# A change to a kernel

A Trainium2 kernel in raw Bass. Each change is traced through the code before it is run; then its result is given, and at the end why.

## The inputs

The reference program's inputs, by name, type and shape:

~~~text
x: float32 [64, 128, 128]
ctx_1024: float32 [64, 120, 128]
L0_attn_sink_bias: float32 []
L0_attn_Wq: float32 [128, 128]
L0_attn_bq: float32 [128]
L0_attn_Wk: float32 [32, 128]
L0_attn_bk: float32 [32]
L0_attn_Wv: float32 [32, 128]
L0_attn_bv: float32 [32]
L0_attn_Wo: float32 [128, 128]
L0_attn_bo: float32 [128]
L0_xattn_wq: float32 [128, 128]
L0_xattn_bq: float32 [128]
L0_xattn_wk: float32 [128, 128]
L0_xattn_bk: float32 [128]
L0_xattn_wv: float32 [128, 128]
L0_xattn_bv: float32 [128]
L0_xattn_wo: float32 [128, 128]
L0_xattn_bo: float32 [128]
L0_ffn_router_w: float32 [16, 128]
L0_ffn_gate_up_w: float32 [16, 128, 256]
L0_ffn_down_w: float32 [16, 128, 128]
L0_ffn_shared_gate_w: float32 [256, 128]
L0_ffn_shared_up_w: float32 [256, 128]
L0_ffn_shared_down_w: float32 [128, 256]
~~~

## The kernel

This version passes the check below. Parts that the changes do not touch are left out, as marked.

~~~python
from contextlib import ExitStack
import numpy as np
import concourse.bass as bass
from concourse import mybir
F32 = mybir.dt.float32
F16 = mybir.dt.float16
BF16 = mybir.dt.bfloat16
U32 = mybir.dt.uint32
I32 = mybir.dt.int32
ALU = mybir.AluOpType
ACT = mybir.ActivationFunctionType
AX = mybir.AxisListType
TILES, P, D = 64, 128, 128
SK = 120
H, KV, HD = 8, 2, 16
WIN = 32
XH, XD = 16, 8
E, EH = 16, 128
SH = 256
EPS = 1e-5
FP16_MIN = -65504.0
REGION = TILES * P + P
DUMMY = E * REGION
BLOCKS = (2 * TILES * P + E * (P - 1)) // P + 1
PAIRS = BLOCKS // 2
SPARE = BLOCKS - 2 * TILES
ROWS = DUMMY + SPARE * P
W = D + 1
TOKENS = TILES * P
RING = 8
GRING = 4
SKEW = {"ln1": -2, "sproj": -1, "self": 0, "ln2": 0, "xproj": 1, "cross": 2, "xout": 3, "ln3": 3, "ffn": 4}
FIRST_STEP, LAST_STEP = -2, TILES + 3
AHEAD = 4
CONSTANTS = 14
EARLY = 6
LOOP_FROM, LOOP_TO = 5, TILES - 2
PACKS = {
    "first": (("ident", P), ("small", 64), ("bq", 1), ("bk", 1), ("xbq", 1), ("xbk", 1), ("sink", 1), ("bv", KV * HD), ("bo", D), ("wq", P), ("wk", P), ("wv", KV * HD)),
    "second": (("wo", D), ("xbv", D), ("xbo", D), ("xwq", D), ("xwk", D), ("xwv", D), ("xwo", D), ("router", E)),
    "third": (("shared", 2 * SH), ("shared_down", 2 * D)),
}
def constants():
    p = np.arange(P)
    band = (p[None, :] <= p[:, None]) & (p[None, :] > p[:, None] - WIN)
    small = np.zeros((P, 64), np.float32)
    small[:, 0:2] = 2 * p[:, None] + np.arange(2)
    small[:, 42] = np.where(p < TILES, p * P, 2 * TOKENS)
    small[:, 38:42] = (p[:, None] % 64 // HD) == np.arange(4)
    small[:, 2:6] = (p[:, None] % 32 // XD) == np.arange(4)
    small[:, 6:22] = np.arange(E)
    small[:, 22:38] = np.arange(E) * REGION
    return {
        "c_band": np.concatenate([np.eye(P), np.where(band, 0.0, FP16_MIN)], 1).astype(np.float16),
        "c_tri": np.concatenate([p[:, None] < p[None, :], np.ones((P, P))], 1).astype(np.float16),
        "small": small, "ident": np.eye(P, dtype=np.float32),
        "c_dest": (2 * (np.arange(TILES)[None, :, None] * P + p[:, None, None]) + np.arange(2)).astype(np.uint32),
        "c_fill": np.concatenate([np.zeros(((E + SPARE) * P, D)), 2 * TOKENS + np.arange((E + SPARE) * P)[:, None]], 1).astype(np.uint32),
    }
def decoder_program(nc, A, out):
    sent = nc.dram_tensor("sent_rows", [ROWS, W], F32, kind="Internal").ap()
    made = nc.dram_tensor("made_rows", [2 * TOKENS + (E + SPARE) * P, D], F32, kind="Internal").ap()
    with ExitStack() as ctx:
        def sb(name, shape, dt=F32):
            return ctx.enter_context(nc.sbuf_tensor(name, shape, dt))
        def sem(name):
            return ctx.enter_context(nc.semaphore(name))
        X = sb("X", [P, TILES, D])
        ctx_now = sb("ctx_now", [SK, D])
        packs_sb = {name: sb("pack_" + name, [P, sum(n for _, n in parts)]) for name, parts in PACKS.items()}
# ... lines 71 to 76 left out
        w_sq, w_sk, w_sv, w_so, w_xq, w_xk, w_xv, w_xo = (part[n] for n in "wq wk wv wo xwq xwk xwv xwo".split())
        w_router, w_shared, ident, small = part["router"], part["shared"], part["ident"], part["small"]
        w_sdown = part["shared_down"].rearrange("p (c d) -> p c d", c=2)
        b_q, b_k, bx_q, bx_k, sink, b_v, b_o, bx_v, bx_o = (part[n] for n in "bq bk xbq xbk sink bv bo xbv xbo".split())
        b_q4 = sb("b_q4", [P, 1])
        w_up = sb("w_up", [P, E, 2 * EH])
        w_down = sb("w_down", [P, E, D])
        band = sb("band", [P, 2, P], F16); tri = sb("tri", [P, 2, P], F16)
        half_s, half_x, iota_e, base0 = small[:, 38:42], small[:, 2:6], small[:, 6:22], small[:, 22:38]
        block_no, step_no = small[:, 0:2], small[:, 42:43]
        minus_half = sb("minus_half", [P, 1])
        dest = sb("dest", [P, TILES, 2], U32)
        bk_half = sb("bk_half", [P, 4]); bxk_half = sb("bxk_half", [P, 4]); minus_sink = sb("minus_sink", [P, 1])
        ones_s = sb("ones_s", [P, 2, 32]); ones_x = sb("ones_x", [P, 4, 32])
        stats = {n: sb(f"stats_{n}", [P, 6]) for n in ("ln1", "ln2", "ln3")}
        mv = {n: sb(f"mv_{n}", [P, 2]) for n in ("ln1", "ln2", "ln3")}
        var = {n: sb(f"var_{n}", [P, 1]) for n in ("ln1", "ln2", "ln3")}
        rstd = {n: sb(f"rstd_{n}", [P, 1]) for n in ("ln1", "ln2", "ln3")}
        xn = {n: sb(f"xn_{n}", [P, D]) for n in ("ln1", "ln2", "ln3")}
        shift = {n: sb(f"shift_{n}", [P, 1]) for n in ("ln1", "ln2", "ln3")}
        rows_sent = sb("rows_sent", [P, 2, W])
        xT_s = sb("xT_s", [P, P]); q_s = sb("q_s", [P, P]); k_s = sb("k_s", [P, 4, P])
        v_s = sb("v_s", [P, KV, 2, 32])
        rowmax = sb("rowmax", [P, H]); nmax_s = sb("nmax_s", [P, H]); esink = sb("esink", [P, H, HD]); z_s = sb("z_s", [P, H, P]); e_s = sb("e_s", [P, H, P])
        rden_s = sb("rden_s", [P, P]); oT_s = sb("oT_s", [P, P]); xb_s = sb("xb_s", [P, D])
        xcT = sb("xcT", [P, P + SK]); q_x = sb("q_x", [P, P]); k_x = sb("k_x", [P, 4, SK])
        v_x = sb("v_x", [P, 4, 4, 32])
        max_x = sb("max_x", [P, XH]); z_x = sb("z_x", [P, XH, SK]); e_x = sb("e_x", [P, XH, P])
        rden_x = sb("rden_x", [P, P]); oT_x = sb("oT_x", [P, P]); xb_x = sb("xb_x", [P, D])
        xT_f = sb("xT_f", [P, P]); th_f = sb("th_f", [P, SH]); g_f = sb("g_f", [P, SH]); h_f = sb("h_f", [P, SH]); hT_f = sb("hT_f", [P, 2, P])
# ... lines 107 to 109 left out
        GATE = sb("GATE", [P, TILES, 2])
# ... lines 111 to 118 left out
        PS = ctx.enter_context(nc.psum_tensor("PS", [P, 8, 512], F32))
        SC = [PS[:, 0:2, :], PS[:, 2:4, :]]
        TR = [PS[:, 4, :], PS[:, 5, :]]
        M0, M1, M2, M3 = (PS[:, b, :] for b in (6, 7, 2, 3))
# ... lines 123 to 131 left out
        S = {n: sem(n) for n in names}
# ... lines 133 to 140 left out
        def entry(row, j):
            return table[0:1, row, j:j + 1] if isinstance(j, int) else table[0:1, row, bass.ds(j, 1)]
        def steps_of(eng, body):
            for i in range(FIRST_STEP, LOOP_FROM):
                body(i)
            with eng.Fori(LOOP_FROM, LOOP_TO) as i:
                body(i)
            for i in range(LOOP_TO, LAST_STEP + 1):
                body(i)
        def runs(stage, i):
            return not isinstance(i, int) or 0 <= i - SKEW[stage] < TILES
        def done(stage, i):
            n = i - SKEW[stage] + 1
            return max(0, min(TILES, n)) if isinstance(i, int) else n
        def before(stage, i):
            return done(stage, i - 1)
        def wait(eng, name, n, per=1):
            if isinstance(n, int) and n <= 0:
                return
            eng.wait_ge(S[name], n * per if per != 1 else n)
        def tile(buf, stage, i):
            t = i - SKEW[stage]
            return buf[:, t, :] if isinstance(t, int) else buf[:, bass.ds(t, 1), :].rearrange("p a d -> p (a d)")
        def passed(eng):
            eng.sem_inc(S["passed"], 1)
        def met(eng):
            eng.wait_ge(S["s_const"], CONSTANTS)
        def wait_part(eng, name, n, parts, c):
            eng.wait_ge(S[name], n * parts - (parts - 1 - c))
        def pairs_of(eng, body):
            for j in range(2 * RING):
                body(j, j % RING)
            with eng.Fori(2, PAIRS // RING) as r:
                for u in range(RING):
                    body(r * RING + u, u)
            for j in range(PAIRS, PAIRS + 3):
                body(j, j % RING)
        def own_block(v):
            a = v[0:SK]
            return bass.AP(tensor=a.tensor, offset=a.offset, ap=[[4 * 4 * 32, SK], [4 * 32, 4], [32 + XD, 4], [1, XD]])
        def fill_tail(eng, e):
            r = eng.value_load(tail[0:1, e:e + 1], min_val=0, max_val=DUMMY - P)
            eng.dma_start(sent[bass.ds(r, P), :], A["c_fill"][e * P:(e + 1) * P, :].bitcast(F32)).then_inc(S[f"tail{e // 2}"], 16)
        block = ctx.enter_context(nc.Block())
        @block.sync
        def _(sp):
            for dst, src in ((packs_sb["first"], A["first"]), (packs_sb["second"], A["second"])):
                sp.dma_start(dst[:], src).then_inc(S["w_early"], 16)
            for t in range(AHEAD):
                sp.dma_start(X[:, t, :], A["x"][t, :, :]).then_inc(S["x_in"], 16)
                sp.wait_ge(S["x_in"], t * 16 + 16)
            for dst, src in ((w_up, A["gate_up"].rearrange("e p n -> p e n")), (w_down, A["down"].rearrange("e p n -> p e n"))):
                sp.dma_start(dst[:], src).then_inc(S["w_late"], 16)
            sp.dma_start(ctx_now[:], A["ctx"][0, :, :]).then_inc(S["ctx_in"], 16)
            with sp.Fori(1, TILES - AHEAD + 1) as t:
                sp.dma_start(X[:, bass.ds(t + (AHEAD - 1), 1), :], A["x"][bass.ds(t + (AHEAD - 1), 1), :, :].rearrange("a p d -> p a d")).then_inc(S["x_in"], 16)
                sp.wait_ge(S["x_T_ps"], t)
                sp.dma_start(ctx_now[:], A["ctx"][bass.ds(t, 1), :, :].rearrange("a p d -> p (a d)")).then_inc(S["ctx_in"], 16)
                sp.wait_ge(S["x_in"], t * 16 + AHEAD * 16)
                passed(sp)
            for t in range(TILES - AHEAD + 1, TILES):
                sp.wait_ge(S["x_T_ps"], t)
                sp.dma_start(ctx_now[:], A["ctx"][t, :, :]).then_inc(S["ctx_in"], 16)
            for b in range(SPARE):
                sp.dma_start(sent[DUMMY + b * P:DUMMY + (b + 1) * P, :], A["c_fill"][(E + b) * P:(E + b + 1) * P, :].bitcast(F32)).then_inc(S["zeroed"], 16)
            sp.wait_ge(S["zeroed"], 16 * SPARE)
            sp.wait_ge(S["t_tail"], 1)
            for e in range(0, E // 2, 2):
                fill_tail(sp, e)
            sp.wait_ge(S["f_sent"], 32 * TILES)
            sp.wait_ge(S["t_table"], 1)
            def load(j, u):
                for a in range(2):
                    r = sp.value_load(entry(a, j), min_val=0, max_val=ROWS - P)
                    sp.dma_start(rows_in[:, u, a, :], sent[bass.ds(r, P), :]).then_inc(S[f"e_in{u}"], 16)
            for j in range(RING):
                if j < E // 2:
                    sp.wait_ge(S[f"tail{j}"], 32)
                load(j, j)
                if E // 2 + 2 * j < E:
                    fill_tail(sp, E // 2 + 2 * j)
            with sp.Fori(1, PAIRS // RING) as r:
                for u in range(RING):
                    sp.wait_ge(S[f"e_out{u}"], r * 32)
                    load(r * RING + u, u)
            for u in range(RING):
                sp.wait_ge(S[f"e_out{u}"], 32 * (PAIRS // RING))
            def fetch(n, u):
                src = made[n * 4 * P:(n + 1) * 4 * P, :] if isinstance(n, int) else made[bass.ds(n * (4 * P), 4 * P), :]
                sp.dma_start(back[:, u, :, :, :].rearrange("p t s d -> p t (s d)"), src.rearrange("(t p s) d -> p t (s d)", t=2, s=2)).then_inc(S[f"g_back{u}"], 16)
            for n in range(GRING):
                fetch(n, n)
            with sp.Fori(1, TILES // 2 // GRING) as r:
                for u in range(GRING):
                    sp.wait_ge(S["g_done"], r * (2 * GRING) + (2 * u + 2 - 2 * GRING))
                    fetch(r * GRING + u, u)
        @block.tensor
        def _(pe):
            pe.wait_ge(S["w_early"], 16 * EARLY)
            pe.wait_ge(S["w_half"], 1)
            def step(i):
                n_sp, n_s, n_xp, n_x, n_xo, n_f = (done(s, i) for s in ("sproj", "self", "xproj", "cross", "xout", "ffn"))
                b_sp, b_s, b_xp, b_x, b_xo, b_f = (before(s, i) for s in ("sproj", "self", "xproj", "cross", "xout", "ffn"))
                def read(*readers):
                    for name, n, per in readers[:1] if not isinstance(i, int) else readers:
                        wait(pe, name, n, per)
                def cross_scores(half):
                    for b in range(2):
                        g = 2 * half + b
                        mm = pe.matmul(SC[1 - half][:, b, 0:4 * SK], q_x[32 * g:32 * g + 32, :],
                                       k_x[32 * g:32 * g + 32, :, :].rearrange("p h k -> p (h k)"),
                                       start=True, stop=True, tile_position=(32 * g, 0))
                    mm.then_inc(S["x_sc"], 1)
                def cross_transposes(c):
                    wait_part(pe, "x_z", n_x, 2, c // 2)
                    if c < 2:
                        wait_part(pe, "s_e", n_s, 2, c) if runs("self", i) else wait(pe, "s_e", n_s, 2)
                        if isinstance(i, int):
                            wait(pe, "x_e", b_x, 4)
                    else:
                        wait_part(pe, "x_e", n_x, 4, c - 2)
                    for j in range(4):
                        mm = pe.transpose(TR[c % 2][0:SK, j * P:(j + 1) * P], z_x[:, 4 * c + j, :], ident[:])
                    mm.then_inc(S["x_tr"], 1)
                if runs("self", i):
                    wait(pe, "s_q", n_s)
                    wait(pe, "s_k", n_s)
                    read(("x_z", b_x, 2), ("s_z", b_s, 1))
                    for b in range(2):
                        pe.matmul(SC[0][:, b, :].rearrange("p (h k) -> p h k", k=P), band[:, 0, :],
                                  band[:, 1:2, :].to_broadcast([P, 4, P]), start=True, stop=False)
                        mm = pe.matmul(SC[0][:, b, :], q_s[64 * b:64 * b + 64, :], k_s[64 * b:64 * b + 64, :, :].rearrange("p h k -> p (h k)"),
                                       start=False, stop=True, tile_position=(64 * b, 0))
                    mm.then_inc(S["s_sc"], 1)
                if runs("ffn", i):
                    wait(pe, "ln3_x", n_f)
                    read(("s_done", b_s, 1), ("x_done", b_xo, 1), ("f_logit", b_f, 1))
                    pe.transpose(M0[:, 0:P], xn["ln3"][:], ident[:]).then_inc(S["f_xT_ps"], 1)
                if runs("cross", i):
                    wait(pe, "x_q", n_x)
# ... lines 281 to 284 left out
                if runs("ffn", i):
                    wait(pe, "f_xT", n_f)
                    pe.matmul(M0[:, 0:E], xT_f[:], w_router[:], start=True, stop=True).then_inc(S["f_lg_ps"], 1)
                    read(("f_done", b_f, 1))
                    pe.matmul(M1[:, :], xT_f[:], w_shared[:], start=True, stop=True).then_inc(S["f_gu_ps"], 1)
                if runs("xout", i):
                    wait(pe, "x_e", n_xo, 4)
                    wait(pe, "x_v", n_xo)
                    read(("f_logit", n_f, 1), ("s_done", b_s, 1), ("x_done", b_xo, 1))
                    for part, of in ((0, lambda g, hl: v_x[0:SK, g, hl, :]), (1, lambda g, hl: ones_x[0:SK, hl, :])):
                        for hl in range(4):
                            for g in range(4):
                                mm = pe.matmul(M0[32 * g:32 * g + 32, part * P:(part + 1) * P], of(g, hl), e_x[0:SK, 4 * g + hl, :],
                                               start=(hl == 0), stop=(hl == 3), tile_position=(0, 32 * g))
                    mm.then_inc(S["x_pv"], 1)
                if runs("cross", i):
                    read(("s_z", n_s, 1), ("x_z", b_x, 2))
                    cross_scores(1)
                if runs("self", i):
                    wait(pe, "s_z", n_s)
                    read(("x_e", b_x, 4), ("s_e", b_s, 2))
                    for c in range(2):
                        for j in range(4):
                            mm = pe.transpose(TR[c][:, j * P:(j + 1) * P], z_s[:, 4 * c + j, :], ident[:])
                        mm.then_inc(S["s_tr"], 1)
                if runs("cross", i):
                    wait_part(pe, "x_z", n_x, 2, 0)
                    pe.matmul(M3[0:SK, 0:P], xcT[:, P:P + SK], w_xv[:], start=True, stop=True).then_inc(S["x_v_ps"], 1)
                if runs("xproj", i):
                    wait(pe, "ln2_x", n_xp)
                    wait(pe, "ctx_in", n_xp, 16)
# ... lines 316 to 318 left out
                    pe.transpose(M2[:, 0:P], xn["ln2"][:], ident[:])
                    pe.transpose(M2[:, P:P + SK], ctx_now[:], ident[0:SK, 0:SK]).then_inc(S["x_T_ps"], 1)
                if runs("sproj", i):
                    wait(pe, "ln1_x", n_sp)
                    if isinstance(i, int):
                        wait(pe, "x_k", b_xp)
                        wait(pe, "s_k", b_sp)
                    pe.transpose(M2[:, 256:256 + P], xn["ln1"][:], ident[:]).then_inc(S["s_xT_ps"], 1)
                if runs("xout", i):
                    wait(pe, "x_oT", n_xo)
                    pe.matmul(M0[:, 0:D], oT_x[:], w_xo[:], start=True, stop=True).then_inc(S["x_out_ps"], 1)
                if runs("ffn", i):
                    wait(pe, "f_h", n_f)
                    for c in range(2):
                        mm = pe.transpose(M1[:, c * P:(c + 1) * P], h_f[:, c * P:(c + 1) * P], ident[:])
                    mm.then_inc(S["f_hT_ps"], 1)
                if runs("cross", i):
                    cross_transposes(0)
                    cross_transposes(1)
                if runs("xproj", i):
                    wait(pe, "x_T", n_xp)
                    wait(pe, "s_xT", n_sp)
                    pe.matmul(M2[:, 0:P], w_xq[:], xcT[:, 0:P], start=True, stop=True)
                    pe.matmul(M2[:, P:P + SK], w_xk[:], xcT[:, P:P + SK], start=True, stop=True).then_inc(S["x_qk_ps"], 1)
                if runs("sproj", i):
                    wait(pe, "s_xT", n_sp)
                    wait(pe, "x_T", n_xp)
                    pe.matmul(M2[:, 248:376], w_sq[:], xT_s[:], start=True, stop=True)
                    pe.matmul(M2[:, 376:504], w_sk[:], xT_s[:], start=True, stop=True).then_inc(S["s_qk_ps"], 1)
                if runs("ffn", i):
                    wait(pe, "f_hots", n_f)
                    read(("x_v", n_x, 1), ("s_v", n_s, 1), ("f_base", b_f, 1))
                    pe.matmul(M3[:, 0:E], tri[:, 0, :], hots[:], start=True, stop=True)
                    pe.matmul(M3[:, E:2 * E], tri[:, 1, :], hots[:], start=True, stop=True).then_inc(S["f_rank_ps"], 1)
                if runs("self", i):
                    wait(pe, "s_e", n_s, 2)
                    wait(pe, "s_esink", n_s)
                    wait(pe, "s_v", n_s)
                    read(("x_done", n_xo, 1), ("s_done", b_s, 1), ("f_logit", n_f, 1))
                    for hl in range(2):
                        for g in range(4):
                            pe.matmul(M0[32 * g:32 * g + 32, 0:P], v_s[:, g // 2, hl, :], e_s[:, 2 * g + hl, :],
                                      start=(hl == 0), stop=(hl == 1), tile_position=(0, 32 * g))
                    pe.matmul(M0[:, P:2 * P], esink[:].rearrange("p h d -> p (h d)"), ident[:],
                              start=True, stop=False)
                    for hl in range(2):
                        for g in range(4):
                            mm = pe.matmul(M0[32 * g:32 * g + 32, P:2 * P], ones_s[:, hl, :], e_s[:, 2 * g + hl, :],
                                           start=False, stop=(hl == 1), tile_position=(0, 32 * g))
                    mm.then_inc(S["s_pv"], 1)
                if runs("ffn", i):
                    wait(pe, "f_hT", n_f)
                    pe.matmul(M1[:, 0:D], hT_f[:, 0, :], w_sdown[:, 0, :], start=True, stop=False)
                    pe.matmul(M1[:, 0:D], hT_f[:, 1, :], w_sdown[:, 1, :], start=False, stop=True).then_inc(S["f_dn_ps"], 1)
                if runs("cross", i):
                    cross_transposes(2)
                    cross_transposes(3)
                if runs("sproj", i):
                    read(("f_base", n_f, 1), ("x_v", n_x, 1), ("s_v", b_sp, 1))
                    pe.matmul(M3[:, 0:KV * HD], xT_s[:], w_sv[:], start=True, stop=True).then_inc(S["s_v_ps"], 1)
                if runs("self", i):
                    wait(pe, "s_oT", n_s)
                    pe.matmul(M0[:, 0:D], oT_s[:], w_so[:], start=True, stop=True).then_inc(S["s_out_ps"], 1)
            steps_of(pe, step)
            pe.wait_ge(S["t_full"], 1)
            pe.matmul(M3[:, 0:E], tri[:, 1, :], full[:], start=True, stop=True).then_inc(S["t_blocks"], 1)
            pe.wait_ge(S["t_offsets"], 1)
            for r in range(3):
                mm = pe.transpose(M2[0:1, r * PAIRS:(r + 1) * PAIRS], off_f[0:PAIRS, r:r + 1], ident[0:PAIRS, 0:PAIRS])
            mm.then_inc(S["t_rows"], 1)
            XT, HT = PS[:, 0, :], PS[:, 1, :]
            Y = [PS[:, 4, :], PS[:, 7, :]]
            GU = [PS[:, 5, :], PS[:, 6, :]]
# ... lines 392 to 398 left out
            def look_up(j, u, ago):
                if isinstance(j, int) and not 0 <= j + ago < PAIRS:
                    return
                if u + ago not in expert_at:
                    both = pe.value_load(entry(2, j + ago), min_val=0, max_val=E * E - 1)
                    expert_at[u + ago] = [both % E, both // E]
            def pair(j, u):
# ... lines 406 to 420 left out
                if not static or 0 <= j < PAIRS:
# ... lines 422 to 428 left out
                    for a in range(2):
                        mm = pe.transpose(XT[:, a * P:(a + 1) * P], rows_in[:, u, a, 0:D], ident[:])
                    mm.then_inc(S["e_xT_ps"], 1)
                if not static or 0 <= j - 3 < PAIRS:
                    pe.wait_ge(S["e_hT"], j - 2)
                    if not static or j - 4 > 0:
                        pe.wait_ge(S["e_y"], j - 4)
                    for a in range(2):
                        mm = pe.matmul(Y[(u - 3) % 2][:, a * D:(a + 1) * D], hT_e[:, a, :], w_down[:].rearrange("p e n -> p (e n)")[:, bass.ds(expert_at[u - 3][a] * D, D)],
                                       start=True, stop=True)
                    mm.then_inc(S["e_y_ps"], 1)
                if not static or 0 <= j - 2 < PAIRS:
                    pe.wait_ge(S["e_h"], j - 1)
                    if not static or j - 2 > 0:
                        pe.wait_ge(S["e_hT"], j - 2)
                    for a in range(2):
                        mm = pe.transpose(HT[:, a * P:(a + 1) * P], h_e[:, (u - 2) % 2, a, :], ident[:])
                    mm.then_inc(S["e_hT_ps"], 1)
            pairs_of(pe, pair)
        @block.scalar
        def _(act):
            for dst, src in ((band, A["c_band"].rearrange("p (a b) -> p a b", a=2)), (packs_sb["third"], A["third"]),
                             (tri, A["c_tri"].rearrange("p (a b) -> p a b", a=2)), (dest, A["c_dest"])):
                act.dma_start(dst[:], src).then_inc(S["w_early"], 16)
            act.wait_ge(S["w_early"], 16 * EARLY)
            nc.scalar.mul(b_q4[:], b_q, 1.0 / HD ** 0.5).then_inc(S["b_ready"], 1)
            nc.scalar.mul(bk_half[:], half_s, b_k).then_inc(S["b_ready"], 1)
            nc.scalar.mul(bxk_half[:], half_x, bx_k).then_inc(S["b_ready"], 1)
            act.wait_ge(S["b_ready"], 3)
            def step(i):
                n_sp, n_s, n_xp, n_x, n_f = (done(s, i) for s in ("sproj", "self", "xproj", "cross", "ffn"))
                b_f = before("ffn", i)
                def normed(ln, ago, *waits):
                    wait(act, ln + "_shift", done(ln, i - ago))
                    for name, n, per in waits:
                        wait(act, name, n, per)
                    nc.scalar.activation(xn[ln][:, 0:D], tile(X, ln, i - ago), ACT.Identity, bias=shift[ln][:], scale=rstd[ln][:]).then_inc(S[ln + "_x"], 1)
                def cross_exp(c):
                    wait_part(act, "x_tr", n_x, 4, c)
                    nc.scalar.activation(e_x[0:SK, 4 * c:4 * c + 4, :], TR[c % 2][0:SK, :].rearrange("p (h q) -> p h q", q=P),
                                         ACT.Exp, scale=1.0 / XD ** 0.5).then_inc(S["x_e"], 1)
                if runs("ffn", i):
                    wait(act, "f_xT_ps", n_f)
                    wait(act, "f_gu_ps", b_f)
                    nc.scalar.copy(xT_f[:], M0[:, 0:P]).then_inc(S["f_xT"], 1)
                if runs("self", i):
                    wait(act, "s_max", n_s)
                    wait(act, "s_tr", before("self", i), 2)
                    for h in range(H):
                        z = nc.scalar.activation(z_s[:, h, :], SC[0][:, h // 4, (h % 4) * P:(h % 4 + 1) * P], ACT.Identity, bias=nmax_s[:, h:h + 1])
                    z.then_inc(S["s_z"], 1)
                if runs("ffn", i):
                    wait(act, "f_gu_ps", n_f)
                    wait(act, "f_g", b_f)
                    nc.scalar.activation(th_f[:], M1[:, 0:SH], ACT.Tanh, scale=0.5).then_inc(S["f_th"], 1)
                if runs("xproj", i):
                    normed("ln2", 1, ("x_T_ps", before("xproj", i), 1))
                if runs("self", i):
                    wait(act, "s_pv", before("self", i))
                    nc.scalar.activation(esink[:], nmax_s[:].rearrange("p (h a) -> p h a", a=1).to_broadcast([P, H, HD]), ACT.Exp, bias=sink).then_inc(S["s_esink"], 1)
                if runs("ffn", i):
                    wait(act, "f_top", n_f)
                    nc.scalar.activation(tile(GATE, "ffn", i), top[:, 0:2], ACT.Tanh, scale=0.5).then_inc(S["f_gate"], 1)
                if runs("self", i):
                    for c in range(2):
                        wait_part(act, "s_tr", n_s, 2, c)
                        nc.scalar.activation(e_s[:, 4 * c:4 * c + 4, :], TR[c].rearrange("p (h q) -> p h q", q=P), ACT.Exp).then_inc(S["s_e"], 1)
                if runs("xproj", i):
                    wait(act, "x_T_ps", n_xp)
                    wait(act, "s_xT_ps", n_sp)
                    wait(act, "x_v_ps", n_x)
                    nc.scalar.copy(xcT[:], M2[:, 0:P + SK]).then_inc(S["x_T"], 1)
                if runs("sproj", i):
                    wait(act, "s_xT_ps", n_sp)
                    wait(act, "x_T_ps", n_xp)
                    wait(act, "s_v_ps", before("sproj", i))
                    nc.scalar.copy(xT_s[:], M2[:, 256:256 + P]).then_inc(S["s_xT"], 1)
                if runs("ffn", i):
                    wait(act, "f_hT_ps", n_f)
                    wait(act, "f_dn_ps", b_f)
                    nc.scalar.copy(hT_f[:].rearrange("p c q -> p (c q)"), M1[:, 0:2 * P]).then_inc(S["f_hT"], 1)
                if runs("cross", i):
                    wait(act, "x_pv", before("cross", i))
                    cross_exp(0)
                    cross_exp(1)
                if runs("sproj", i):
                    wait(act, "s_qk_ps", n_sp)
                    wait(act, "x_qk_ps", n_xp)
                    wait(act, "s_sc", n_s)
                    nc.scalar.activation(q_s[:], M2[:, 248:376], ACT.Identity, bias=b_q4[:], scale=1.0 / HD ** 0.5).then_inc(S["s_q"], 1)
                    for h in range(4):
                        k = nc.scalar.activation(k_s[:, h, :], M2[:, 376:504], ACT.Identity, bias=bk_half[:, h:h + 1], scale=half_s[:, h:h + 1])
                    k.then_inc(S["s_k"], 1)
                if runs("xproj", i):
                    wait(act, "x_qk_ps", n_xp)
                    wait(act, "s_qk_ps", n_sp)
                    wait(act, "x_sc", n_x, 2)
                    nc.scalar.activation(q_x[:], M2[:, 0:P], ACT.Identity, bias=bx_q).then_inc(S["x_q"], 1)
                    for h in range(4):
                        k = nc.scalar.activation(k_x[:, h, :], M2[:, P:P + SK], ACT.Identity, bias=bxk_half[:, h:h + 1], scale=half_x[:, h:h + 1])
# ... lines 529 to 537 left out
            XT, HT = PS[:, 0, :], PS[:, 1, :]
            GU = [PS[:, 5, :], PS[:, 6, :]]
# ... lines 540 to 542 left out
            def pair(j, u):
# ... lines 544 to 554 left out
                if not static or 0 <= j - 2 < PAIRS:
                    act.wait_ge(S["e_hT_ps"], j - 1)
                    if not static or j - 2 > 0:
                        act.wait_ge(S["e_y_ps"], j - 2)
                    nc.scalar.copy(hT_e[:].rearrange("p a q -> p (a q)"), HT[:, 0:2 * P]).then_inc(S["e_hT"], 1)
            pairs_of(act, pair)
            with act.Fori(0, TILES // 2) as n:
# ... lines 562 to 565 left out
        def _(dve):
            nc.vector.memset(minus_half[:], -0.5).then_inc(S["s_const"], 1)
            nc.vector.memset(v_s[:], 0.0).then_inc(S["s_const"], 1)
            nc.vector.memset(v_x[:], 0.0).then_inc(S["s_const"], 1)
            nc.vector.memset(ones_s[:], 0.0).then_inc(S["s_const"], 1)
            nc.vector.memset(ones_x[:], 0.0).then_inc(S["s_const"], 1)
            nc.vector.memset(ends[:], 0.0).then_inc(S["s_const"], 1)
            dve.wait_ge(S["s_const"], 6)
            for hl in range(2):
                nc.vector.memset(ones_s[:, hl, hl * HD:(hl + 1) * HD], 1.0).then_inc(S["s_const"], 1)
            for hl in range(4):
                nc.vector.memset(ones_x[:, hl, hl * XD:(hl + 1) * XD], 1.0).then_inc(S["s_const"], 1)
            dve.wait_ge(S["w_early"], 16 * EARLY)
            nc.vector.tensor_copy(base[:], base0).then_inc(S["s_const"], 1)
            nc.vector.tensor_scalar(minus_sink[:], sink, -1.0, None, ALU.mult).then_inc(S["s_const"], 1)
            dve.wait_ge(S["s_const"], CONSTANTS)
            def statistics(ln, i, *waits):
                met(dve)
                for name, n, per in waits:
                    wait(dve, name, n, per)
                wait(dve, ln + "_mv", before(ln, i))
                nc.vector.bn_stats(stats[ln][:], tile(X, ln, i)).then_inc(S[ln + "_stats"], 1)
            def aggregate(ln, i):
                met(dve)
                wait(dve, ln + "_stats", done(ln, i))
                wait(dve, ln + "_x", before(ln, i))
                nc.vector.bn_aggr(mv[ln][:], stats[ln][:]).then_inc(S[ln + "_mv"], 1)
            def step(i):
                n_s, n_x, n_xo, n_f = (done(s, i) for s in ("self", "cross", "xout", "ffn"))
                b_f = before("ffn", i)
                def cross_max(half):
                    wait_part(dve, "x_sc", n_x, 2, half)
                    nc.vector.tensor_reduce(max_x[:, 8 * half:8 * half + 8], SC[1 - half][:, :, 0:4 * SK].rearrange("p b (h k) -> p b h k", k=SK),
                                            AX.X, ALU.max).then_inc(S["x_max"], 1)
                def cross_less(half):
                    part = slice(8 * half, 8 * half + 8)
                    wait_part(dve, "x_max", n_x, 2, half)
                    wait(dve, "x_tr", before("cross", i), 4)
                    nc.vector.tensor_tensor(z_x[:, part, :].rearrange("p (b h) k -> p b h k", b=2),
                                            SC[1 - half][:, :, 0:4 * SK].rearrange("p b (h k) -> p b h k", k=SK),
                                            max_x[:, part].rearrange("p (b h a) -> p b h a", b=2, a=1).to_broadcast([P, 2, 4, SK]),
                                            ALU.subtract).then_inc(S["x_z"], 1)
                if runs("self", i):
                    wait(dve, "s_sc", n_s)
                    wait(dve, "s_max", before("self", i))
                    nc.vector.tensor_reduce(rowmax[:], SC[0].rearrange("p b (h k) -> p (b h) k", k=P), AX.X, ALU.max, negate=True).then_inc(S["s_rowmax"], 1)
                    wait(dve, "s_rowmax", n_s)
                    wait(dve, "s_z", before("self", i))
                    wait(dve, "s_esink", before("self", i))
                    nc.vector.tensor_scalar(nmax_s[:], rowmax[:], minus_sink[:], None, ALU.min).then_inc(S["s_max"], 1)
                if runs("ffn", i):
                    wait(dve, "f_lg_ps", n_f)
                    wait(dve, "f_topi", b_f)
                    nc.vector.tensor_copy(logit[:], M0[:, 0:E]).then_inc(S["f_logit"], 1)
                if runs("cross", i):
                    cross_max(0)
                if runs("cross", i):
                    cross_less(0)
                if runs("ffn", i):
                    met(dve)
                    wait(dve, "f_logit", n_f)
                    wait(dve, "f_gate", b_f)
                    nc.vector.max(top[:], logit[:]).then_inc(S["f_top"], 1)
                    wait(dve, "f_th", n_f)
                    nc.vector.scalar_tensor_tensor(out=g_f[:], in0=th_f[:], scalar=1.0, in1=M1[:, 0:SH], op0=ALU.add, op1=ALU.mult).then_inc(S["f_g"], 1)
                    met(dve)
                    wait(dve, "f_top", n_f)
# ... lines 633 to 681 left out
                if runs("ffn", i):
                    nc.vector.tensor_tensor(picked[:], hot[:], place[:].rearrange("p (a e) -> p a e", a=1).to_broadcast([P, 2, E]),
                                            ALU.mult).then_inc(S["f_pick"], 1)
                    wait(dve, "f_pick", n_f)
                    nc.vector.tensor_reduce(row_f[:], picked[:], AX.X, ALU.add).then_inc(S["f_rowf"], 1)
                    wait(dve, "f_rowf", n_f)
                    wait(dve, "f_sent", b_f, 32)
                    nc.vector.tensor_copy(row_i[:], row_f[:]).then_inc(S["f_row"], 1)
                if runs("self", i):
                    wait(dve, "s_pv", n_s)
                    wait(dve, "s_oT", before("self", i))
                    nc.vector.reciprocal(rden_s[:], M0[:, P:2 * P]).then_inc(S["s_rden"], 1)
                    wait(dve, "s_rden", n_s)
                    wait(dve, "s_out_ps", before("self", i))
                    nc.vector.tensor_tensor(oT_s[:], M0[:, 0:P], rden_s[:], ALU.mult).then_inc(S["s_oT"], 1)
                if runs("ffn", i):
                    wait(dve, "f_dn_ps", n_f)
                    nc.vector.tensor_tensor(tile(X, "ffn", i), M1[:, 0:D], tile(X, "ffn", i), ALU.add).then_inc(S["f_done"], 1)
                if runs("sproj", i):
                    wait(dve, "s_v_ps", done("sproj", i))
                    wait(dve, "s_pv", n_s)
                    for hl in range(2):
                        v = nc.vector.tensor_tensor(v_s[:, :, hl, hl * HD:(hl + 1) * HD], M3[:, 0:KV * HD].rearrange("p (h d) -> p h d", h=KV),
                                                    b_v[:].rearrange("p (h d) -> p h d", h=KV), ALU.add)
                    v.then_inc(S["s_v"], 1)
                if runs("self", i):
                    wait(dve, "s_out_ps", n_s)
                    wait(dve, "s_xb", n_s)
                    nc.vector.tensor_tensor(tile(X, "self", i), M0[:, 0:D], xb_s[:], ALU.add).then_inc(S["s_done"], 1)
                if runs("ln2", i):
                    statistics("ln2", i, ("s_done", n_s, 1))
# ... lines 713 to 715 left out
            def link(ins):
                chain[0] += 1
                ins.then_inc(S["t_step"], 1)
                dve.wait_ge(S["t_step"], chain[0])
# ... lines 720 to 744 left out
            Y = [PS[:, 4, :], PS[:, 7, :]]
            GU = [PS[:, 5, :], PS[:, 6, :]]
# ... lines 747 to 788 left out
            def root(ln, i):
                n, last = done(ln, i), before(ln, i)
                wait(pool, ln + "_mv", n)
                wait(pool, ln + "_rstd", last)
                passed(pool)
                nc.gpsimd.tensor_scalar(var[ln][:], mv[ln][:, 1:2], EPS, 1.0, ALU.add, ALU.mult).then_inc(S[ln + "_var"], 1)
                wait(pool, ln + "_x", last)
                wait(pool, ln + "_var", n)
                nc.gpsimd.tensor_tensor(rstd[ln][:], var[ln][:], minus_half[:], ALU.pow).then_inc(S[ln + "_rstd"], 1)
                wait(pool, ln + "_rstd", n)
                passed(pool)
                nc.gpsimd.tensor_scalar(shift[ln][:], mv[ln][:, 0:1], -1.0, rstd[ln][:], ALU.mult, ALU.mult).then_inc(S[ln + "_shift"], 1)
# ... lines 801 to 838 left out
def kernel(**inputs):
# ... lines 840 to 842 left out
    rows = lambda b: np.tile(b[None, :], (P, 1))
# ... lines 844 to 862 left out
    aps = {n: nc.dram_tensor(n, v.shape, mybir.dt.from_np(v.dtype), kind="ExternalInput").ap() for n, v in arrays.items()}
    out = nc.dram_tensor("out", [TILES, P, D], F32, kind="ExternalOutput").ap()
# ... lines 865 to 868 left out
~~~

## The check

Each version is built for the chip and then run in the instruction-level simulator with its race detector on. The run must end, and the outputs must be finite and agree with the reference within bounds. A version can fail by a data race, a semaphore race, a deadlock, NaN or inf, wrong values, a read of memory that it has not written, or a refusal by the build. The simulator fills memory that was never written with NaN and refuses most reads of bytes that still belong to an earlier tile.

## Change 1, to the kernel above

~~~diff
--- before.py
+++ after.py
@@ -32,7 +32,7 @@
 SKEW = {"ln1": -2, "sproj": -1, "self": 0, "ln2": 0, "xproj": 1, "cross": 2, "xout": 3, "ln3": 3, "ffn": 4}
 FIRST_STEP, LAST_STEP = -2, TILES + 3
 AHEAD = 4
-CONSTANTS = 14
+CONSTANTS = 16
 EARLY = 6
 LOOP_FROM, LOOP_TO = 5, TILES - 2
 PACKS = {
@@ -42,7 +42,8 @@
 }
 def constants():
     p = np.arange(P)
-    band = (p[None, :] <= p[:, None]) & (p[None, :] > p[:, None] - WIN)
+    r = np.arange(2 * WIN)
+    band = (r[None, :] <= p[:, None] % WIN + WIN) & (r[None, :] > p[:, None] % WIN) & (r[None, :] + (p[:, None] // WIN - 1) * WIN >= 0)
     small = np.zeros((P, 64), np.float32)
     small[:, 0:2] = 2 * p[:, None] + np.arange(2)
     small[:, 42] = np.where(p < TILES, p * P, 2 * TOKENS)
@@ -81,13 +82,13 @@
         b_q4 = sb("b_q4", [P, 1])
         w_up = sb("w_up", [P, E, 2 * EH])
         w_down = sb("w_down", [P, E, D])
-        band = sb("band", [P, 2, P], F16); tri = sb("tri", [P, 2, P], F16)
+        band = sb("band", [P, P + 2 * WIN], F16); tri = sb("tri", [P, 2, P], F16)
         half_s, half_x, iota_e, base0 = small[:, 38:42], small[:, 2:6], small[:, 6:22], small[:, 22:38]
         block_no, step_no = small[:, 0:2], small[:, 42:43]
         minus_half = sb("minus_half", [P, 1])
         dest = sb("dest", [P, TILES, 2], U32)
         bk_half = sb("bk_half", [P, 4]); bxk_half = sb("bxk_half", [P, 4]); minus_sink = sb("minus_sink", [P, 1])
-        ones_s = sb("ones_s", [P, 2, 32]); ones_x = sb("ones_x", [P, 4, 32])
+        ones_s = sb("ones_s", [P, 32]); ones_x = sb("ones_x", [P, 4, 32])
         stats = {n: sb(f"stats_{n}", [P, 6]) for n in ("ln1", "ln2", "ln3")}
         mv = {n: sb(f"mv_{n}", [P, 2]) for n in ("ln1", "ln2", "ln3")}
         var = {n: sb(f"var_{n}", [P, 1]) for n in ("ln1", "ln2", "ln3")}
@@ -95,9 +96,9 @@
         xn = {n: sb(f"xn_{n}", [P, D]) for n in ("ln1", "ln2", "ln3")}
         shift = {n: sb(f"shift_{n}", [P, 1]) for n in ("ln1", "ln2", "ln3")}
         rows_sent = sb("rows_sent", [P, 2, W])
-        xT_s = sb("xT_s", [P, P]); q_s = sb("q_s", [P, P]); k_s = sb("k_s", [P, 4, P])
-        v_s = sb("v_s", [P, KV, 2, 32])
-        rowmax = sb("rowmax", [P, H]); nmax_s = sb("nmax_s", [P, H]); esink = sb("esink", [P, H, HD]); z_s = sb("z_s", [P, H, P]); e_s = sb("e_s", [P, H, P])
+        xT_s = sb("xT_s", [P, WIN + P]); q_s = sb("q_s", [P, P]); k_s = sb("k_s", [P, 4, WIN + P])
+        v_s = sb("v_s", [P, P // WIN, KV, 32])
+        rowmax = sb("rowmax", [P, H]); nmax_s = sb("nmax_s", [P, H]); esink = sb("esink", [P, H, HD]); z_s = sb("z_s", [P, H, 2 * WIN]); e_s = sb("e_s", [P, H // 2, P])
         rden_s = sb("rden_s", [P, P]); oT_s = sb("oT_s", [P, P]); xb_s = sb("xb_s", [P, D])
         xcT = sb("xcT", [P, P + SK]); q_x = sb("q_x", [P, P]); k_x = sb("k_x", [P, 4, SK])
         v_x = sb("v_x", [P, 4, 4, 32])
@@ -254,9 +255,7 @@
                 def cross_transposes(c):
                     wait_part(pe, "x_z", n_x, 2, c // 2)
                     if c < 2:
-                        wait_part(pe, "s_e", n_s, 2, c) if runs("self", i) else wait(pe, "s_e", n_s, 2)
-                        if isinstance(i, int):
-                            wait(pe, "x_e", b_x, 4)
+                        read(*((("s_e", n_s, 1),) if c == 1 else ()), ("x_e", b_x, 4))
                     else:
                         wait_part(pe, "x_e", n_x, 4, c - 2)
                     for j in range(4):
@@ -266,11 +265,12 @@
                     wait(pe, "s_q", n_s)
                     wait(pe, "s_k", n_s)
                     read(("x_z", b_x, 2), ("s_z", b_s, 1))
-                    for b in range(2):
-                        pe.matmul(SC[0][:, b, :].rearrange("p (h k) -> p h k", k=P), band[:, 0, :],
-                                  band[:, 1:2, :].to_broadcast([P, 4, P]), start=True, stop=False)
-                        mm = pe.matmul(SC[0][:, b, :], q_s[64 * b:64 * b + 64, :], k_s[64 * b:64 * b + 64, :, :].rearrange("p h k -> p (h k)"),
-                                       start=False, stop=True, tile_position=(64 * b, 0))
+                    for kv in range(KV):
+                        scores = SC[0][:, kv, 0:4 * 2 * WIN].rearrange("p (h k) -> p h k", k=2 * WIN)
+                        pe.matmul(scores, band[:, 0:P], band[:, P:].rearrange("p (a k) -> p a k", a=1).to_broadcast([P, 4, 2 * WIN]), start=True, stop=False)
+                        for b in range(0, P, WIN):
+                            mm = pe.matmul(scores[b:b + WIN], q_s[64 * kv:64 * kv + 64, b:b + WIN],
+                                           k_s[64 * kv:64 * kv + 64, :, b:b + 2 * WIN], start=False, stop=True, tile_position=(64 * kv, b))
                     mm.then_inc(S["s_sc"], 1)
                 if runs("ffn", i):
                     wait(pe, "ln3_x", n_f)
@@ -302,11 +302,10 @@
                     cross_scores(1)
                 if runs("self", i):
                     wait(pe, "s_z", n_s)
-                    read(("x_e", b_x, 4), ("s_e", b_s, 2))
-                    for c in range(2):
-                        for j in range(4):
-                            mm = pe.transpose(TR[c][:, j * P:(j + 1) * P], z_s[:, 4 * c + j, :], ident[:])
-                        mm.then_inc(S["s_tr"], 1)
+                    read(("x_e", b_x, 4), ("s_e", b_s, 1))
+                    for g in range(H // 2):
+                        mm = pe.transpose(TR[1][:, g * P:(g + 1) * P], z_s[:, 2 * g:2 * g + 2, :].rearrange("p h k -> p (h k)"), ident[:])
+                    mm.then_inc(S["s_tr"], 1)
                 if runs("cross", i):
                     wait_part(pe, "x_z", n_x, 2, 0)
                     pe.matmul(M3[0:SK, 0:P], xcT[:, P:P + SK], w_xv[:], start=True, stop=True).then_inc(S["x_v_ps"], 1)
@@ -343,28 +342,27 @@
                 if runs("sproj", i):
                     wait(pe, "s_xT", n_sp)
                     wait(pe, "x_T", n_xp)
-                    pe.matmul(M2[:, 248:376], w_sq[:], xT_s[:], start=True, stop=True)
-                    pe.matmul(M2[:, 376:504], w_sk[:], xT_s[:], start=True, stop=True).then_inc(S["s_qk_ps"], 1)
+                    pe.matmul(M2[:, 248:376], w_sq[:], xT_s[:, WIN:], start=True, stop=True)
+                    pe.matmul(M2[:, 376:504], w_sk[:], xT_s[:, WIN:], start=True, stop=True).then_inc(S["s_qk_ps"], 1)
                 if runs("ffn", i):
                     wait(pe, "f_hots", n_f)
                     read(("x_v", n_x, 1), ("s_v", n_s, 1), ("f_base", b_f, 1))
                     pe.matmul(M3[:, 0:E], tri[:, 0, :], hots[:], start=True, stop=True)
                     pe.matmul(M3[:, E:2 * E], tri[:, 1, :], hots[:], start=True, stop=True).then_inc(S["f_rank_ps"], 1)
                 if runs("self", i):
-                    wait(pe, "s_e", n_s, 2)
+                    wait(pe, "s_e", n_s)
                     wait(pe, "s_esink", n_s)
                     wait(pe, "s_v", n_s)
                     read(("x_done", n_xo, 1), ("s_done", b_s, 1), ("f_logit", n_f, 1))
-                    for hl in range(2):
+                    for b in range(P // WIN):
                         for g in range(4):
-                            pe.matmul(M0[32 * g:32 * g + 32, 0:P], v_s[:, g // 2, hl, :], e_s[:, 2 * g + hl, :],
-                                      start=(hl == 0), stop=(hl == 1), tile_position=(0, 32 * g))
+                            pe.matmul(M0[32 * g:32 * g + 32, b * WIN:(b + 1) * WIN], v_s[:, b, g // 2, :], e_s[:, g, b * WIN:(b + 1) * WIN],
+                                      start=True, stop=True, tile_position=(0, 32 * g))
                     pe.matmul(M0[:, P:2 * P], esink[:].rearrange("p h d -> p (h d)"), ident[:],
                               start=True, stop=False)
-                    for hl in range(2):
-                        for g in range(4):
-                            mm = pe.matmul(M0[32 * g:32 * g + 32, P:2 * P], ones_s[:, hl, :], e_s[:, 2 * g + hl, :],
-                                           start=False, stop=(hl == 1), tile_position=(0, 32 * g))
+                    for g in range(4):
+                        mm = pe.matmul(M0[32 * g:32 * g + 32, P:2 * P], ones_s[:], e_s[:, g, :],
+                                       start=False, stop=True, tile_position=(0, 32 * g))
                     mm.then_inc(S["s_pv"], 1)
                 if runs("ffn", i):
                     wait(pe, "f_hT", n_f)
@@ -375,7 +373,11 @@
                     cross_transposes(3)
                 if runs("sproj", i):
                     read(("f_base", n_f, 1), ("x_v", n_x, 1), ("s_v", b_sp, 1))
-                    pe.matmul(M3[:, 0:KV * HD], xT_s[:], w_sv[:], start=True, stop=True).then_inc(S["s_v_ps"], 1)
+                    for b in range(P // WIN):
+                        for hl in range(2):
+                            mm = pe.matmul(M3[64 * hl:64 * hl + 64, b * KV * HD:(b + 1) * KV * HD], xT_s[:, b * WIN:(b + 2) * WIN], w_sv[:],
+                                           start=True, stop=True, tile_position=(0, 64 * hl))
+                    mm.then_inc(S["s_v_ps"], 1)
                 if runs("self", i):
                     wait(pe, "s_oT", n_s)
                     pe.matmul(M0[:, 0:D], oT_s[:], w_so[:], start=True, stop=True).then_inc(S["s_out_ps"], 1)
@@ -447,7 +449,7 @@
             pairs_of(pe, pair)
         @block.scalar
         def _(act):
-            for dst, src in ((band, A["c_band"].rearrange("p (a b) -> p a b", a=2)), (packs_sb["third"], A["third"]),
+            for dst, src in ((band, A["c_band"]), (packs_sb["third"], A["third"]),
                              (tri, A["c_tri"].rearrange("p (a b) -> p a b", a=2)), (dest, A["c_dest"])):
                 act.dma_start(dst[:], src).then_inc(S["w_early"], 16)
             act.wait_ge(S["w_early"], 16 * EARLY)
@@ -471,12 +473,6 @@
                     wait(act, "f_xT_ps", n_f)
                     wait(act, "f_gu_ps", b_f)
                     nc.scalar.copy(xT_f[:], M0[:, 0:P]).then_inc(S["f_xT"], 1)
-                if runs("self", i):
-                    wait(act, "s_max", n_s)
-                    wait(act, "s_tr", before("self", i), 2)
-                    for h in range(H):
-                        z = nc.scalar.activation(z_s[:, h, :], SC[0][:, h // 4, (h % 4) * P:(h % 4 + 1) * P], ACT.Identity, bias=nmax_s[:, h:h + 1])
-                    z.then_inc(S["s_z"], 1)
                 if runs("ffn", i):
                     wait(act, "f_gu_ps", n_f)
                     wait(act, "f_g", b_f)
@@ -484,15 +480,15 @@
                 if runs("xproj", i):
                     normed("ln2", 1, ("x_T_ps", before("xproj", i), 1))
                 if runs("self", i):
+                    wait(act, "s_max", n_s)
                     wait(act, "s_pv", before("self", i))
                     nc.scalar.activation(esink[:], nmax_s[:].rearrange("p (h a) -> p h a", a=1).to_broadcast([P, H, HD]), ACT.Exp, bias=sink).then_inc(S["s_esink"], 1)
                 if runs("ffn", i):
                     wait(act, "f_top", n_f)
                     nc.scalar.activation(tile(GATE, "ffn", i), top[:, 0:2], ACT.Tanh, scale=0.5).then_inc(S["f_gate"], 1)
                 if runs("self", i):
-                    for c in range(2):
-                        wait_part(act, "s_tr", n_s, 2, c)
-                        nc.scalar.activation(e_s[:, 4 * c:4 * c + 4, :], TR[c].rearrange("p (h q) -> p h q", q=P), ACT.Exp).then_inc(S["s_e"], 1)
+                    wait(act, "s_tr", n_s)
+                    nc.scalar.activation(e_s[:], TR[1].rearrange("p (g q) -> p g q", q=P), ACT.Exp).then_inc(S["s_e"], 1)
                 if runs("xproj", i):
                     wait(act, "x_T_ps", n_xp)
                     wait(act, "s_xT_ps", n_sp)
@@ -502,7 +498,7 @@
                     wait(act, "s_xT_ps", n_sp)
                     wait(act, "x_T_ps", n_xp)
                     wait(act, "s_v_ps", before("sproj", i))
-                    nc.scalar.copy(xT_s[:], M2[:, 256:256 + P]).then_inc(S["s_xT"], 1)
+                    nc.scalar.copy(xT_s[:, WIN:], M2[:, 256:256 + P]).then_inc(S["s_xT"], 1)
                 if runs("ffn", i):
                     wait(act, "f_hT_ps", n_f)
                     wait(act, "f_dn_ps", b_f)
@@ -517,7 +513,7 @@
                     wait(act, "s_sc", n_s)
                     nc.scalar.activation(q_s[:], M2[:, 248:376], ACT.Identity, bias=b_q4[:], scale=1.0 / HD ** 0.5).then_inc(S["s_q"], 1)
                     for h in range(4):
-                        k = nc.scalar.activation(k_s[:, h, :], M2[:, 376:504], ACT.Identity, bias=bk_half[:, h:h + 1], scale=half_s[:, h:h + 1])
+                        k = nc.scalar.activation(k_s[:, h, WIN:], M2[:, 376:504], ACT.Identity, bias=bk_half[:, h:h + 1], scale=half_s[:, h:h + 1])
                     k.then_inc(S["s_k"], 1)
                 if runs("xproj", i):
                     wait(act, "x_qk_ps", n_xp)
@@ -570,9 +566,11 @@
             nc.vector.memset(ones_s[:], 0.0).then_inc(S["s_const"], 1)
             nc.vector.memset(ones_x[:], 0.0).then_inc(S["s_const"], 1)
             nc.vector.memset(ends[:], 0.0).then_inc(S["s_const"], 1)
-            dve.wait_ge(S["s_const"], 6)
+            nc.vector.memset(k_s[:], 0.0).then_inc(S["s_const"], 1)
+            nc.vector.memset(xT_s[:], 0.0).then_inc(S["s_const"], 1)
+            dve.wait_ge(S["s_const"], 8)
             for hl in range(2):
-                nc.vector.memset(ones_s[:, hl, hl * HD:(hl + 1) * HD], 1.0).then_inc(S["s_const"], 1)
+                nc.vector.memset(ones_s[64 * hl:64 * hl + 64, hl * HD:(hl + 1) * HD], 1.0).then_inc(S["s_const"], 1)
             for hl in range(4):
                 nc.vector.memset(ones_x[:, hl, hl * XD:(hl + 1) * XD], 1.0).then_inc(S["s_const"], 1)
             dve.wait_ge(S["w_early"], 16 * EARLY)
@@ -608,11 +606,15 @@
                 if runs("self", i):
                     wait(dve, "s_sc", n_s)
                     wait(dve, "s_max", before("self", i))
-                    nc.vector.tensor_reduce(rowmax[:], SC[0].rearrange("p b (h k) -> p (b h) k", k=P), AX.X, ALU.max, negate=True).then_inc(S["s_rowmax"], 1)
+                    nc.vector.tensor_reduce(rowmax[:], SC[0][:, :, 0:4 * 2 * WIN].rearrange("p b (h k) -> p b h k", k=2 * WIN), AX.X, ALU.max, negate=True).then_inc(S["s_rowmax"], 1)
                     wait(dve, "s_rowmax", n_s)
                     wait(dve, "s_z", before("self", i))
                     wait(dve, "s_esink", before("self", i))
                     nc.vector.tensor_scalar(nmax_s[:], rowmax[:], minus_sink[:], None, ALU.min).then_inc(S["s_max"], 1)
+                    wait(dve, "s_max", n_s)
+                    wait(dve, "s_tr", before("self", i))
+                    nc.vector.tensor_tensor(z_s[:].rearrange("p (b h) k -> p b h k", b=KV), SC[0][:, :, 0:4 * 2 * WIN].rearrange("p b (h k) -> p b h k", k=2 * WIN),
+                                            nmax_s[:].rearrange("p (b h a) -> p b h a", b=KV, a=1).to_broadcast([P, KV, 4, 2 * WIN]), ALU.add).then_inc(S["s_z"], 1)
                 if runs("ffn", i):
                     wait(dve, "f_lg_ps", n_f)
                     wait(dve, "f_topi", b_f)
@@ -701,8 +703,9 @@
                     wait(dve, "s_v_ps", done("sproj", i))
                     wait(dve, "s_pv", n_s)
                     for hl in range(2):
-                        v = nc.vector.tensor_tensor(v_s[:, :, hl, hl * HD:(hl + 1) * HD], M3[:, 0:KV * HD].rearrange("p (h d) -> p h d", h=KV),
-                                                    b_v[:].rearrange("p (h d) -> p h d", h=KV), ALU.add)
+                        rows = slice(64 * hl, 64 * hl + 64)
+                        v = nc.vector.tensor_tensor(v_s[rows, :, :, hl * HD:(hl + 1) * HD], M3[rows, 0:P].rearrange("p (b h d) -> p b h d", h=KV, d=HD),
+                                                    b_v[rows, :].rearrange("p (a h d) -> p a h d", a=1, h=KV).to_broadcast([64, P // WIN, KV, HD]), ALU.add)
                     v.then_inc(S["s_v"], 1)
                 if runs("self", i):
                     wait(dve, "s_out_ps", n_s)
~~~

### Trace

1. Hunks in order.
- `CONSTANTS` 14 to 16 (`s_const`).
- `band` mask becomes [128, 64]; the SBUF `band` becomes [P, 192] F16.
- `ones_s` [P, 32]; `xT_s` [P, 160]; `k_s` [P, 4, 160]; `v_s` [P, 4, 2, 32]; `z_s` [P, 8, 64]; `e_s` [P, 4, 128].
- `cross_transposes` c<2: waits on `s_e`, `x_e` go through `read`.
- Self scores: banks 0, 1, columns 0:256, tiles `(64 * kv, b)`.
- Self transposes: four into `TR[1]` (bank 5), `s_tr` once a step.
- q/k projections read `xT_s[:, WIN:]`.
- PV and denominator matmuls into `M0` (bank 6), `s_e` once a step.
- V projection: eight matmuls into `M3` (bank 3).
- ScalarE: `band` load; `z_s` block removed; `s_max` wait before `esink`; one Exp from `TR[1]`; writes to `xT_s[:, WIN:]`, `k_s[:, h, WIN:]`.
- VectorE: two memsets, `ones_s` by halves, narrower reduce, new `z_s` add (`s_z`), `v_s` by halves.

2. Counts. VectorE increments `s_const` 8 + 2 + 4 + 2 = 16 times, equal to `CONSTANTS`; before it was 6 + 2 + 4 + 2 = 14. `s_tr`, `s_e`, `s_z` each rise once a self step, and every printed wait on them now uses per 1. `cross_transposes(1)` waits `s_e >= n_s`; ScalarE's Exp needs only `s_tr >= n_s`, raised earlier in the same TensorE step. No cycle appears in the printed lines.

3. Values. For p = 40, p % 32 = 8: the mask allows r in 9..40. Block b = 32 reads `k_s[..., 32:96]`, padded column 32 + r, key r; keys 9..40 match the old band p-31..p. For p = 5, r in 6..37 with r - 32 >= 0 gives keys 0..5. The transpose puts (hl, r) on partition 64·hl + r; `v_s` rows 64·hl + r hold the value of padded token 32b + r in columns hl·16:(hl+1)·16, and `ones_s` has the same pattern. Padded keys carry -65504, so their Exp is 0, given zero padding.

4. PSUM flags and operands. The band matmul has `start=True` over all 128 partitions of bank kv; each `scores[b:b + WIN]` accumulates on its own quadrant. The two row tiles (0 and 64) write different banks. PV groups are single matmuls with start and stop; the `esink` matmul sets bits on columns 128:256 and the four `ones_s` matmuls add. The new VectorE add has one PSUM input and one SBUF input. The `v_s` add has `M3[rows]`, `b_v[rows]` and output at one start partition. Tile positions equal the start partitions 0/32/64/96. The index ranges end at `b + 64 = 160` and `(3 + 2) * 32 = 160`, in bounds.

5. New writers: `nc.vector.memset(k_s[:], 0.0)` and `nc.vector.memset(xT_s[:], 0.0)` cover the whole buffers, including `WIN:`, which ScalarE writes. Is ScalarE's first write ordered after them? At i = -1 the copy to `xT_s[:, WIN:]` waits `s_xT_ps >= 1`; that transpose waits `ln1_x >= 1`; `normed` waits `ln1_shift`; `root` waits `ln1_mv`; `aggregate` begins with `met(dve)`, `s_const >= 16`. The chain carries both memsets, and the `k_s` write and TensorE's reads of the padding follow it. The ln1 calls themselves lie in left-out lines of `step`. On the printed functions the suspicion closes.

6. Removed ScalarE block: it took `wait(act, "s_max", n_s)` and `wait(act, "s_tr", before("self", i), 2)` with it. The first is restored before `esink`; the second moved to VectorE before the `z_s` write. `nmax_s` read after write on VectorE is closed by `wait(dve, "s_max", n_s)`. TensorE's transposes wait `s_z >= n_s`; `cross_scores(1)` into `SC[0]` reads `("s_z", n_s, 1)` first.

7. Banks 0/1, loop trip i = 10. Self scores keep only `x_z >= 2·b_x`. The last reader of `SC[0]` is `cross_less(1)` of step 9, which VectorE issues after its `z_s` add; TensorE also waited `s_z` of step 9 before that step's transposes. Both readers are covered.

8. `TR[1]`, self transposes at i = 10: `read` keeps `x_e >= 4·b_x`, the Exp of chunk 3 of step 9. ScalarE's self Exp of step 9 was waited by `wait(pe, "s_e", n_s)` before PV in step 9. `cross_transposes(1)` keeps `s_e >= n_s`; at i = 64, 65 (static) it waits `s_e >= 64` and `x_e >= 4·b_x`. Ordered.

9. `TR[0]`, `cross_transposes(0)`: for c = 0 the tuple is empty, so `readers[:1]` is `("x_e", b_x, 4)`, in loop and static steps alike. The previous reader, `cross_exp(2)` of the step before, is covered. Self no longer uses `TR[0]`.

10. `e_s` write after read. ScalarE's Exp waits `s_tr >= n_s`; earlier in the step it waited `s_pv >= before("self", i)`, raised by the last `ones_s` matmul; the Trainium skill's page "TensorE: Matmul & The Clock Gate" states that matmuls complete in program order, so all PV reads are done. ScalarE's own previous write of `e_s` is ordered through `s_e`, `s_pv`.

11. `xT_s` write after read: `wait(act, "s_v_ps", before("sproj", i))`, now on the last of eight matmuls; covered by the same rule. `v_s` writes wait `s_pv >= n_s` and `s_v_ps`. The two halves write different partitions. `M3` columns 0:128 are wider than before (0:32). Earlier readers of bank 3: `f_base` of this step (kept first), `x_v` of this step, waited in this read in static steps and as first reader at the rank matmuls in loop steps, `cross_less(0)`, waited by `wait_part(pe, "x_z", n_x, 2, 0)`, and the `v_s` add of the step before, waited by `wait(pe, "s_v", n_s)` before PV. Later writers: `cross_scores(0)` writes `SC[1]`, banks 2 and 3, in the next step. Its waits after `wait(pe, "x_q", n_x)` lie in left-out lines 281 to 284. From printed lines: self scores at step i wait `s_q`, `s_k` only, so the order after VectorE's `s_v` read of `M3` needs a further link.

12. That link: what orders `cross_scores(0)` of step i after the `v_s` add of step i-1? The old add read `M3[:, 0:32]` at the same place in VectorE's order, and `cross_scores(0)` writes columns 0:480, so the pair and its position are unchanged. A printed link exists when ffn runs: in loop steps, `s_done >= b_s`, raised by the add that follows the `v_s` add on VectorE. In static steps `read` includes `s_done` too, for i >= 4; i = 2, 3 rest on the left-out lines. The diff does not alter this.

13. Transitive order lost by moving `s_z` to VectorE. Formerly `s_z >= n_s` also implied ScalarE's copy `xT_f <- M0[:, 0:P]`, which preceded it. TensorE waits `f_xT >= n_f` directly before writing `M0[:, 0:E]`. Formerly ScalarE's wait on `s_tr` and `s_max` preceded the Tanh and `normed("ln2")`; those keep `f_gu_ps`, `f_g`, `ln2_shift`, `x_T_ps`. `rowmax` and `nmax_s` keep `s_max`, `s_z`, `s_esink` waits. In banks 0/1 ScalarE no longer reads, which removes a pairing. ScalarE reads `nmax_s` alongside VectorE's read, both in SBUF.

14. Reads of unwritten memory: the reduce and add read columns 0:256, all written by the band matmul; `M3[rows, 0:P]` is fully written; `v_s` zeros persist from its memset. SBUF use changes by under 2 KiB, a net fall from `z_s` and `e_s`.

15. Weighing. No fault is certain in the printed lines. The riskiest new accesses are ScalarE's writes over the memset `xT_s` and `k_s`, closed by `met(dve)` in `aggregate`, and the reuse of `TR[1]`, closed by `("s_e", n_s, 1)`. The remaining exposure is a left-out wait on `s_z`, `s_e` or `s_tr`, or the builder's handling of the three-dimensional matmul operands. The version is expected to pass.

Verdict before the run: it passes the check (chance of passing: 66 in 100).

### Result

The version passed the check.

## Why change 1 passed

A near version failed with a data race:

~~~text
PsumBankConflict: PSUM bank conflict (core 0): PE WRITE(PS) and the earlier PE WRITE(PS) both use PSUM bank 0, partitions 0-31, and nothing orders them: the earlier instruction is PE instruction #13 and engine PE is only synchronized with PE instructions through #3. PSUM collision: two Tensor Engine matmuls from different row tiles (stationary operands at SBUF partitions 0 and 64, tiling mode 64x32) write the same PSUM bank quadrant (partitions 0-31 and 0-31) without ordering. The PE array runs different row tiles of one tiling mode concurrently; on trn2 this is NRT error 1004 (PSUM_COLLISION) at 4 or more fp32 columns per matmul and silently wrong sums at 1-2 columns.
[cut]
~~~

From that version to this one (the hunks that bear on the fault; 2 others are left out):

~~~diff
--- before.py
+++ after.py
@@ -266,10 +266,10 @@
                     wait(pe, "s_k", n_s)
                     read(("x_z", b_x, 2), ("s_z", b_s, 1))
-                    scores = SC[0][:, 0, :].rearrange("p (h k) -> p h k", k=2 * WIN)
-                    pe.matmul(scores, band[:, 0:P], band[:, P:].rearrange("p (a k) -> p a k", a=1).to_broadcast([P, H, 2 * WIN]), start=True, stop=False)
                     for kv in range(KV):
+                        scores = SC[0][:, kv, 0:4 * 2 * WIN].rearrange("p (h k) -> p h k", k=2 * WIN)
+                        pe.matmul(scores, band[:, 0:P], band[:, P:].rearrange("p (a k) -> p a k", a=1).to_broadcast([P, 4, 2 * WIN]), start=True, stop=False)
                         for b in range(0, P, WIN):
-                            mm = pe.matmul(scores[b:b + WIN, 4 * kv:4 * kv + 4, :], q_s[64 * kv:64 * kv + 64, b:b + WIN],
-                                           k_s[64 * kv:64 * kv + 64, :, b:b + 2 * WIN], start=False, stop=(kv == 1), tile_position=(64 * kv, b))
+                            mm = pe.matmul(scores[b:b + WIN], q_s[64 * kv:64 * kv + 64, b:b + WIN],
+                                           k_s[64 * kv:64 * kv + 64, :, b:b + 2 * WIN], start=False, stop=True, tile_position=(64 * kv, b))
                     mm.then_inc(S["s_sc"], 1)
                 if runs("ffn", i):
~~~

The self-score matmuls are the fragile place. Each one runs at `tile_position=(64 * kv, b)`, so `kv` = 0 and `kv` = 1 are different row tiles, with `q_s` starting at partitions 0 and 64. For equal `b` they write the same 32 output partitions, and no wait stands between them. The line that keeps this right is `scores = SC[0][:, kv, 0:4 * 2 * WIN]`: `kv` picks the bank, 0 or 1. Within one bank the four matmuls share a row tile and write four different quadrants. The kernel before the change kept the same separation with `SC[0][:, b, :]`.

The near version packed all 8 heads × 64 = 512 columns into `SC[0][:, 0, :]` and separated `kv` by columns alone, through `scores[b:b + WIN, 4 * kv:4 * kv + 4, :]`. Its message names bank 0, partitions 0-31, stationary partitions 0 and 64, and mode 64x32. That is likely the `b` = 0 matmul of each `kv`.

The rule: two TensorE writes from different row tiles of one tiling mode must not reach one bank × quadrant unordered, and disjoint columns do not order them. It comes from the message, and the Trainium skill's page "PSUM — Partial Sum Buffer" agrees. This version on a chip: not run.

The trace in hindsight. Step 4 decided it: "The two row tiles (0 and 64) write different banks." Step 15 left this out of its riskiest accesses.

Step 11 is false in "wait `s_q`, `s_k` only": the self scores also pass `read(("x_z", b_x, 2), ("s_z", b_s, 1))`. Step 14 is false in "under 2 KiB": per partition −128 −128 +128 +512 +512 −2048 −2048 = −3200 bytes.

Step 13's "In banks 0/1 ScalarE no longer reads" holds only inside `step`: in `pair`, ScalarE still copies from `HT`, which is `PS[:, 1, :]`.

Steps 5, 7, 8, 9, 11 and 12 rested on left-out calls or waits. The pass settles those, and the builder's acceptance of the three-dimensional matmul operands, for the build and the simulator.

To carry over. When a change narrows the outputs of row-tiled matmuls so that they would fit in one PSUM bank, check that matmuls of one tiling mode with different row positions in `tile_position` still write different banks or quadrants, or have a wait or an explicit drain between them. Separate columns of one bank do not separate them.
